# A change to a kernel

A Trainium2 kernel in raw Bass. Each change is traced through the code before it is run; then its result is given, and at the end why.

## The inputs

From the reference program:

~~~python
kernel_name = 'mk_adaln_d1_jaxref_r8_19fe72'
~~~

The reference program's inputs, by name, type and shape:

~~~text
L0_attn_x: float32 [8, 512, 256]
L0_attn_Wq: float32 [2048, 256]
L0_attn_Wk: float32 [512, 256]
L0_attn_Wv: float32 [512, 256]
L0_attn_Wo: float32 [256, 2048]
L0_ffn_gate_w: float32 [15, 256]
L0_ffn_w1: float32 [15, 176, 256]
L0_ffn_w2: float32 [15, 256, 176]
L0_ffn_w3: float32 [15, 176, 256]
L0_ffn_sw1: float32 [176, 256]
L0_ffn_sw2: float32 [256, 176]
L0_ffn_sw3: float32 [176, 256]
L0_c: float32 [8, 256]
L0_wmod: float32 [256, 1536]
~~~

## The kernel

This version passes the check below. Parts that the changes do not touch are left out, as marked.

~~~python
import math
from contextlib import ExitStack
import concourse.bass as bass
from concourse import mybir
def adaln_moe_kernel(nc, x, c_t, wmod, wqkv_t, wo_t, gate_t, w13_t, w2_t, rope, tabc, tokc, out):
    fp32, f16, bf16, u32 = mybir.dt.float32, mybir.dt.float16, mybir.dt.bfloat16, mybir.dt.uint32
    ALU, ACT, AX = mybir.AluOpType, mybir.ActivationFunctionType, mybir.AxisListType
    B, S, D = x.shape
    TT = S // 128
    KK = D // 128
    HD = 128
    NKV = 4
    NH = 16
    GRP = NH // NKV
    NQK = NKV + NH
    NPROJ = (NQK + NKV) * HD
    VAT = NQK * HD
    E = gate_t.shape[1]
# ... lines 19 to 32 left out
    WSCALE = 16.0
    PSCALE = 1024.0
    SCALE = 1.0 / math.sqrt(HD)
    EPS = 1e-5
    NEG = -1e30
    PW = 1280
# ... lines 39 to 41 left out
    with ctx:
        def sb(name, shape, dt, stack=ctx):
            return stack.enter_context(nc.sbuf_tensor(name, shape, dt))
        def sem(name):
            return ctx.enter_context(nc.semaphore(name))
        xs = sb("xs", [128, B * TT, D], fp32)
# ... lines 48 to 53 left out
        wqkv_hi = sb("wqkv_hi", [128, KK, NPROJ], f16, p1)
        wqkv_lo = sb("wqkv_lo", [128, KK, NPROJ], f16, p1)
        ropes = sb("ropes", [128, 2, S], fp32, p1)
# ... lines 57 to 60 left out
        v_hi = sb("v_hi", [128, TT, NKV * HD], f16, p1)
        v_lo = sb("v_lo", [128, TT, NKV * HD], f16, p1)
        pr = sb("pr", [128, GRP, PW], fp32, p1)
        pt_hi = sb("pt_hi", [128, 2, PW], f16, p1)
        pt_lo = sb("pt_lo", [128, 2, PW], f16, p1)
        qk_hi = sb("qk_hi", [128, NQK, S], f16, p1)
        qk_lo = sb("qk_lo", [128, NQK, S], f16, p1)
        wo_hi = sb("wo_hi", [128, NH, D], f16, p1)
        wo_lo = sb("wo_lo", [128, NH, D], f16, p1)
        hT_hi = sb("hT_hi", [128, KK, S], f16, p1)
        hT_lo = sb("hT_lo", [128, KK, S], f16, p1)
        gate_f = sb("gate_f", [128, KK, E], fp32, p1)
        gate_hi = sb("gate_hi", [128, KK, E], f16, p1)
# ... lines 74 to 133 left out
        aT_lo = sb("aT_lo", [HI, 2, 2, 128], f16, p2)
        tcb, zrow = small[:, 0:512], small[:, 512:512 + W]
        sg = small[:, 800:800 + 2 * INTER].rearrange("p (a b) -> p a b", b=INTER)
        hh = small[:, 1152:1152 + 2 * INTER].rearrange("p (a b) -> p a b", b=INTER)
        p2.close()
        p3 = ExitStack()
# ... lines 140 to 161 stand in the diff
        c_exp, silu_step = sem("c_exp"), sem("silu_step")
        mod_product, mod_step = sem("mod_product"), sem("mod_step")
        mod_stored, rows_a_loaded = sem("mod_stored"), sem("rows_a_loaded")
        rows_b_loaded = sem("rows_b_loaded")
        stats_taken, mean_var = sem("stats_taken"), sem("mean_var")
        var_eps, rstd_set = sem("var_eps"), sem("rstd_set")
# ... lines 168 to 183 left out
        probs_transposed, probs_t_hi = sem("probs_transposed"), sem("probs_t_hi")
# ... lines 185 to 219 left out
        choices_added, sum_gated = sem("choices_added"), sem("sum_gated")
        output_ready = sem("output_ready")
        output_stored = sem("output_stored")
        SLOTS = 2
        PTB = 3
# ... lines 225 to 232 stand in the diff
              for h in (1, 0) for k in range(KK)]
        P2 += [(w2_hi[:, m, h * 2048:(h + 1) * 2048], w2_lo[:, m, h * 2048:(h + 1) * 2048], HI, 2048)
               for h in (1, 0) for m in range(2)]
        STAGE_OF = [0, 1, 0, 1, 2, 1, 2, 2]
        STAGED = [16, 16, 32, 48, 16, 32, 32, 48]
# ... lines 238 to 263 left out
        for n in range(6, NQK):
# ... lines 265 to 267 left out
        Q_POS = {n: q for q, (n, m) in enumerate(UNITS) if m is None}
        V_POS = {m: q for q, (n, m) in enumerate(UNITS) if m is not None}
# ... lines 270 to 297 left out
        def carrier():
            nc.vector.tensor_copy(carry[:, 0:1], ident[:, 0:1])
        def pool_carrier(k=1):
            return nc.gpsimd.tensor_tensor(carry[:, k:k + 1], ident[:, 0:1], ident[:, 1:2], ALU.add)
        @block.sync
# ... lines 303 to 328 stand in the diff
                sp.wait_ge(rope_products, N + 1)
                if N >= RSLOTS:
                    sp.wait_ge(qk_rotated, N - RSLOTS + 1)
                sp.dma_start(rt2[0:64, r, :], turn[64:128, r, :]).then_inc(swapped[r], 16)
                sp.dma_start(rt2[64:128, r, :], turn[0:64, r, :]).then_inc(swapped[r], 16)
            sp.wait_ge(ln1_done, TT)
            mod_rows(ra, 1, 0, 2, rows_a_loaded)
            for n in range(NKV):
# ... lines 337 to 344 stand in the diff
                    mod_rows(rb, b, 2, 3, rows_b_loaded)
                    sp.dma_start(hsh[:, (b - 1) * TT:b * TT, :], hm_b[:, :, 0:D]).then_inc(shared_rows_stored, 16)
                if b + 1 < B:
                    sp.wait_ge(ln1_done, (b + 2) * TT)
                    if b + 2 < B:
                        mod_rows(ra, b + 2, 0, 2, rows_a_loaded)
                    for n in range(NKV):
# ... lines 352 to 363 left out
            sp.wait_ge(qk_lo_set, B * NQK)
# ... lines 365 to 374 left out
            for r in range(UNR):
                load_shared(r)
                if r in (2, UNR - 1):
                    of = slice(0, 2) if r == 2 else slice(2, B)
                    sp.dma_start(gates[:, of, :], mscr[of, 5 * D:6 * D].unsqueeze(0).to_broadcast(
# ... lines 380 to 414 left out
        def _(pool):
# ... lines 416 to 433 left out
            def inverse_std(n):
                pool.wait_ge(mean_var, n + 1)
                nc.gpsimd.tensor_tensor(vare[:, :], mv[:, :, 1], cst[:, 0, :], ALU.add).then_inc(var_eps, 1)
                pool.wait_ge(var_eps, n + 1)
                nc.gpsimd.tensor_tensor(rstd[:, :], vare[:, :], cst[:, 1, :], ALU.pow).then_inc(rstd_set, 1)
# ... lines 439 to 443 left out
            def x_add(b, m):
                pool.wait_ge(out_gated, b + 1)
                at = slice(b * TT + 2 * m, b * TT + 2 * m + 2)
                nc.gpsimd.tensor_tensor(xs[:, at, :], xs[:, at, :], xn[:, 2 * m:2 * m + 2, :],
                                        ALU.add).then_inc(x_updated, 1)
            def modulate(b, m):
                tiles = (2 * m, 2 * m + 1)
                for i in tiles:
                    pool.wait_ge(xn_set, b * TT + i + 1)
                    pool.wait_ge(rows_b_loaded, b * 16 + 16)
                    nc.gpsimd.tensor_tensor(hc[:, i, :], xn[:, i, :], rows_b[:, 2, :], ALU.mult).then_inc(ln2_scaled, 1)
                for i in tiles:
                    pool.wait_ge(ln2_scaled, b * TT + i + 1)
                    pool.wait_ge(shared_rows_stored, b * 16 + 16)
                    nc.gpsimd.tensor_tensor(hm_b[:, i, 0:D], hc[:, i, :], rows_b[:, 1, :], ALU.add).then_inc(ln2_done, 1)
            def rope_sum(b, n):
                r = n % RSLOTS
                pool.wait_ge(swapped[r], ((b * NQK + n) // RSLOTS + 1) * 32)
                nc.gpsimd.tensor_tensor(rt1[:, r, :], rt1[:, r, :], rt2[:, r, :], ALU.subtract).then_inc(qk_rotated, 1)
            def normalise(b, h):
                slot = h % GRP
                for q, i in enumerate(STRIPS):
                    w = 128 * (i + 1)
                    p = pr[:, slot, P_AT[i]:P_AT[i] + w]
# ... lines 468 to 483 left out
            def project_phase(b):
                if b > 1:
                    begin_scatter(b - 2)
                for n in range(NKV - 1 if b > 0 else 0, NQK):
# ... lines 488 to 490 left out
                    if n == 4 and b + 1 < B:
                        inverse_std(ln1_s(b + 1))
# ... lines 493 to 501 left out
            def attention(b):
                for h in range(NH):
                    if h + AHEAD < NH:
                        normalise(b, h + AHEAD)
                    if b > 0:
                        if h == 0:
                            inverse_std(ln2_s(b - 1))
                            mean_shift(b - 1)
                        if h == 2 and b > 1:
                            end_scatter(b - 2)
                        if h in (2, 3):
                            modulate(b - 1, h - 2)
                    if b + 1 < B:
# ... lines 515 to 522 stand in the diff
            begin_scatter(B - 2)
            for j in range(2 * TT):
                scatter(j)
            end_scatter(B - 2)
            def down_lo(n):
                hi, lo, p, w = P2[n]
# ... lines 529 to 533 left out
            def shared_add(n):
                pool.wait_ge(result_evacuated, n + 1 + SLOTS)
                x_tile = xs[:, n:n + 1, :].squeeze(1)
                nc.gpsimd.tensor_tensor(x_tile, x_tile, ys[:, n % UNR, :], ALU.add).then_inc(shared_added, 1)
# ... lines 538 to 541 left out
            inverse_std(2 * B - 1)
# ... lines 543 to 563 left out
            for u in range(0, NRT // UNR):
                for r in range(UNR):
                    pool.wait_ge(result_evacuated, u * UNR + (NSH + r + 1 + SLOTS))
                    pool.wait_ge(send_begun, u * UNR + (r + 1))
                    pool_carrier().then_inc(send_begun, 1)
                    nc.gpsimd.indirect_dma_start(
                        out=yd[:, :], out_offset=bass.IndirectOffsetOnAxis(ap=goal[:, r:r + 1], axis=0),
                        in_=ys[:, r, :], in_offset=None, bounds_check=2 * T - 1,
# ... lines 572 to 589 stand in the diff
                               ps[:, rows_bank(n, m), :].rearrange("p (k t) -> p k t", k=KK)).then_inc(rows_t_hi, 1)
            def rot_hi(b, n):
                act.wait_ge(qk_rotated, b * NQK + n + 1)
                nc.scalar.copy(qk_hi[:, n, :], rt1[:, n % RSLOTS, :]).then_inc(qk_hi_set, 1)
            def values_hi(b, m):
                act.wait_ge(v_product, b * TT + (m + 1))
                nc.scalar.activation(v_hi[:, m, :], ps[:, value_bank(m), :], ACT.Copy,
                                     scale=1.0 / WSCALE).then_inc(v_hi_set, 1)
            def exps(b, h, strips=STRIPS):
                H, slot = b * NH + h, h % GRP
                for i in strips:
                    bank, col = S_BANK[i]
                    w = 128 * (i + 1)
                    act.wait_ge(max_ready, H * TT + M_READY[i])
                    nc.scalar.activation(pr[:, slot, P_AT[i]:P_AT[i] + w], ps[:, bank, col:col + w], ACT.Exp,
                                         bias=negm[:, slot, i:i + 1],
                                         accum_out=rsum[:, slot, i:i + 1]).then_inc(exp_done, 1)
            def transposed_p(b, h, parts=range(PTB)):
                for n in parts:
                    bank, at, w = PT_EVAC[n]
                    act.wait_ge(probs_transposed, (b * NH + h) * PTB + (n + 1))
                    nc.scalar.activation(pt_hi[:, h % 2, at:at + w], ps[:, bank, 0:w], ACT.Copy,
                                         scale=PSCALE).then_inc(probs_t_hi, 1)
            def head_hi(b, h):
                act.wait_ge(pv_product, b * NH + h + 1)
                nc.scalar.activation(qk_hi[:, NKV + h, :], ps[:, 6 + h % 2, :], ACT.Copy,
                                     scale=1.0 / PSCALE).then_inc(head_hi_set, 1)
            def normalise(b, i):
                act.wait_ge(rstd_set, ln2_s(b) + 1)
                act.wait_ge(shift_set, b + 1)
                nc.scalar.activation(xn[:, i, :], xs[:, b * TT + i, :], ACT.Identity, bias=shift[:, i:i + 1],
                                     scale=rstd[:, i:i + 1]).then_inc(xn_set, 1)
# ... lines 622 to 626 left out
            def project_phase(b):
                for n in range(NQK - 2):
# ... lines 629 to 634 left out
            def attention(b):
                for h in range(NH):
# ... lines 637 to 647 left out
                        transposed_p(b, h + 1, (2,))
                    head_hi(b, h)
                    if b > 0 and h in (1, 2):
                        normalise(b - 1, 2 * h - 2)
                        normalise(b - 1, 2 * h - 1)
                    if h in (1, 2):
# ... lines 654 to 659 stand in the diff
                hi, lo, p, w = P2[n]
                st = STAGE[STAGE_OF[n]][0:p, 0:w]
                act.wait_ge(piece_loaded[STAGE_OF[n]], STAGED[n])
                if n < 2 * KK:
                    nc.scalar.activation(hi, st, ACT.Copy, scale=WSCALE).then_inc(up_hi_set, 1)
                else:
# ... lines 666 to 673 stand in the diff
            for n in (4, 2, 5):
                weights_hi(n)
            def weights_hi_part(n, q):
                hi, lo, p, w = P2[n]
                c = slice(q * w // PARTS, (q + 1) * w // PARTS)
                st = STAGE[STAGE_OF[n]][0:p, c]
                act.wait_ge(piece_loaded[STAGE_OF[n]], STAGED[n])
                if n < 2 * KK:
                    nc.scalar.activation(hi[:, c], st, ACT.Copy, scale=WSCALE).then_inc(up_hi_set, 1)
                else:
                    nc.scalar.activation(st, st, ACT.Copy, scale=WSCALE).then_inc(piece_scaled, 1)
# ... lines 685 to 697 left out
            def tile_step(u, r, routed=None):
                for what, n, m, q, home in stages(u, r, routed):
# ... lines 700 to 702 left out
                    if what == "up":
                        act.wait_ge(up_product, n + 1)
                        nc.scalar.activation(sg[:, m % 2, :], ps[:, 2 + m % 2, 0:INTER], ACT.Silu,
                                             scale=1.0 / WSCALE).then_inc(silu_gate, 1)
# ... lines 707 to 715 left out
        def _(dve):
# ... lines 717 to 721 left out
            nc.vector.tensor_scalar(siluT[:, :, :], cE[:, :, :], 1.0, None, ALU.add).then_inc(silu_step, 1)
# ... lines 723 to 726 left out
            def statistics(n, t):
                carrier()
                for i in range(TT):
                    last = nc.vector.bn_stats(bst[:, i, :], xs[:, t + i, :])
# ... lines 731 to 736 left out
            def modulate_first(b, i):
                dve.wait_ge(mean_var, ln1_s(b) + 1)
                dve.wait_ge(rows_a_loaded, b * 16 + 16)
                if b > 2:
                    dve.wait_ge(ln2_scaled, (b - 2) * TT)
                nc.vector.scalar_tensor_tensor(xn[:, i, :], xs[:, b * TT + i, :], mv[:, i, 0:1], rows_a[:, 1, :],
                                               ALU.subtract, ALU.mult).then_inc(ln1_scaled, 1)
            def modulate_first_rest(b, i):
                dve.wait_ge(ln1_scaled, b * TT + i + 1)
                dve.wait_ge(rstd_set, ln1_s(b) + 1)
                nc.vector.scalar_tensor_tensor(hm_a[:, i, :], xn[:, i, :], rstd[:, i:i + 1], rows_a[:, 0, :],
                                               ALU.mult, ALU.add).then_inc(ln1_done, 1)
            def modulate_last(b, i):
                n = ln2_s(b)
                dve.wait_ge(mean_var, n + 1)
                nc.vector.scalar_tensor_tensor(xn[:, i, :], xs[:, b * TT + i, :], mv[:, i, 0:1], rows_b[:, 2, :],
                                               ALU.subtract, ALU.mult).then_inc(xn_set, 1)
                dve.wait_ge(rstd_set, n + 1)
                dve.wait_ge(shared_rows_stored, b * 16 + 16)
                dve.wait_ge(batch_sent, b + 1)
                dve.wait_ge(xn_set, b * TT + i + 1)
                nc.vector.scalar_tensor_tensor(hm_b[:, i, 0:D], xn[:, i, :], rstd[:, i:i + 1], rows_b[:, 1, :],
                                               ALU.mult, ALU.add).then_inc(ln2_done, 1)
# ... lines 760 to 799 stand in the diff
                t = slice(m * 256, (m + 1) * 256)
                nc.vector.tensor_tensor(hT_lo[:, :, t], ps[:, rows_bank(n, m), :].rearrange("p (k t) -> p k t", k=KK),
                                        hT_hi[:, :, t], ALU.subtract).then_inc(rows_t_lo, 1)
            def rot_products(b, n):
                N, r = b * NQK + n, n % RSLOTS
# ... lines 805 to 809 left out
                nc.vector.tensor_tensor(rot[:, r, :, :], ps[:, chunk_bank(n), :].unsqueeze(1).to_broadcast([128, 2, S]),
                                        ropes[:, :, :], ALU.mult).then_inc(rope_products, 1)
            def rot_lo(b, n):
                dve.wait_ge(qk_hi_set, b * NQK + n + 1)
                nc.vector.tensor_tensor(qk_lo[:, n, :], rt1[:, n % RSLOTS, :], qk_hi[:, n, :],
                                        ALU.subtract).then_inc(qk_lo_set, 1)
            def values_lo(b, m):
                dve.wait_ge(v_hi_set, b * TT + (m + 1))
                nc.vector.scalar_tensor_tensor(v_lo[:, m, :], ps[:, value_bank(m), :], 1.0 / WSCALE, v_hi[:, m, :],
# ... lines 819 to 829 left out
            def transposed_p(b, h, parts=range(PTB)):
                for n in parts:
                    bank, at, w = PT_EVAC[n]
                    dve.wait_ge(probs_t_hi, (b * NH + h) * PTB + (n + 1))
                    nc.vector.scalar_tensor_tensor(pt_lo[:, h % 2, at:at + w], ps[:, bank, 0:w], PSCALE,
                                                   pt_hi[:, h % 2, at:at + w], ALU.mult, ALU.subtract).then_inc(probs_t_lo, 1)
            def head_lo(b, h):
                dve.wait_ge(head_hi_set, b * NH + h + 1)
                nc.vector.scalar_tensor_tensor(qk_lo[:, NKV + h, :], ps[:, 6 + h % 2, :], 1.0 / PSCALE,
                                               qk_hi[:, NKV + h, :], ALU.mult, ALU.subtract).then_inc(head_lo_set, 1)
            def residual(b):
                dve.wait_ge(head_projected, b * NH + NH)
                dve.wait_ge(rows_b_loaded, b * 16 + 16)
                if b > 0:
                    dve.wait_ge(ln1_done, min(b + 2, B) * TT)
                nc.vector.scalar_tensor_tensor(xn[:, :, :], ps[:, O_BANK:O_BANK + 2, :].rearrange("p c (t d) -> p (c t) d", d=D),
                                               1.0 / WSCALE, rows_b[:, 0:1, :].to_broadcast([128, TT, D]),
                                               ALU.mult, ALU.mult).then_inc(out_gated, 1)
            def project_phase(b):
                for n in range(NKV - 1 if b > 0 else 0, NQK):
                    if n >= RSLOTS:
                        rot_lo(b, n - RSLOTS)
                    if n - 1 in V_AT:
                        values_lo(b, V_AT[n - 1])
# ... lines 854 to 859 stand in the diff
                                dve.wait_ge(x1_loaded, 16)
                            if b == 1:
                                dve.wait_ge(x_loaded, 16)
                            statistics(ln1_s(b + 1), (b + 1) * TT)
                        if n in LN1_FIRST:
                            modulate_first(b + 1, LN1_FIRST[n])
                        if n in LN1_REST:
                            modulate_first_rest(b + 1, LN1_REST[n])
                    if n in S_AT:
                        maxima(b, S_AT[n])
                    if n - 1 in S_AT:
                        inverse(b, S_AT[n - 1])
                transposed_p(b, 0)
# ... lines 873 to 878 stand in the diff
                        if h == COUNT_AT - 5:
                            router_choice(b - 1)
                        if h == COUNT_AT - 4:
                            router_weights(b - 1)
                        if h == COUNT_AT - 3:
# ... lines 884 to 896 left out
                    if after:
                        if h > NH - NKV:
                            rot_products(b + 1, h - (NH - NKV + 1))
# ... lines 900 to 922 left out
            def router_logits(b):
                dve.wait_ge(logits_ready, b + 1)
                nc.vector.tensor_scalar(lg[:, :, 0:E], ps[:, route_bank(b)[0], 0:TT * 16].rearrange("p (t e) -> p t e", e=16)[:, :, 0:E],
                                        1.0 / WSCALE, None, ALU.mult).then_inc(route_step, 1)
# ... lines 927 to 960 left out
            def expert_rows(b):
                dve.wait_ge(counts_ready, b + 1)
                dve.wait_ge(running_counts, b + 1)
                nc.vector.tensor_tensor(posa[:, 2, :, :], ps[:, route_bank(b)[1], R_AT:R_AT + TT * 16].rearrange("p (t e) -> p t e", e=16)[:, :, 0:E],
                                        run[:, :].unsqueeze(1).to_broadcast([128, TT, E]), ALU.add).then_inc(dest_step, 1)
                dve.wait_ge(dest_step, b * 5 + 2)
                nc.vector.tensor_tensor(run[:, :], run[:, :], ps[:, route_bank(b)[1], R_AT + TT * 16:R_AT + TT * 16 + E], ALU.add).then_inc(running_counts, 1)
            def router_rows(b):
# ... lines 969 to 971 left out
                nc.vector.tensor_reduce(posf[:, :, :], posa[:, 0:2, :, :], AX.X, ALU.add).then_inc(dest_step, 1)
            def router_idxs(b):
                dve.wait_ge(dest_step, b * 5 + 5)
                dve.wait_ge(batch_sent, b + 1)
                nc.vector.tensor_copy(hm_b[:, :, D], posf[:, 1, :])
                nc.vector.tensor_copy(hm_b[:, :, D + 1], tok[:, bass.ds(b * TT, TT)])
# ... lines 978 to 990 stand in the diff
            def weights_lo(n):
                hi, lo, p, w = P2[n]
                dve.wait_ge(up_hi_set, (1, 2, 3, 4)[n])
                nc.vector.scalar_tensor_tensor(lo, STAGE[STAGE_OF[n]][0:p, 0:w], WSCALE, hi, ALU.mult,
                                               ALU.subtract).then_inc(piece_lo_set, 1)
# ... lines 996 to 1006 left out
            def weights_lo_part(n, q):
# ... lines 1008 to 1010 left out
                nc.vector.scalar_tensor_tensor(lo[:, c], STAGE[STAGE_OF[n]][0:p, c], WSCALE, hi[:, c], ALU.mult,
# ... lines 1012 to 1015 left out
            nc.vector.tensor_tensor(xs[:, last_x, :], xs[:, last_x, :], xn[:, :, :], ALU.add).then_inc(x_updated, 1)
# ... lines 1017 to 1030 left out
            def table_counts():
                then(nc.vector.tensor_copy(runu[:, 0:E], run[0:1, :]))
                then(nc.vector.tensor_scalar(runu[:, E:NE], c0(C_E0 + E, 1), float(T), None, ALU.add))
                then(nc.vector.tensor_tensor(cnt, run[:, :], call(C_E0, E), ALU.subtract))
            def table_tiles():
                m = tcb[:, 0:E * 32].rearrange("p (e k) -> p e k", k=32)
                then(nc.vector.tensor_tensor(m, row(cnt, [128, E, 32], 2), row(call(C_K, 32), [128, E, 32], 1), ALU.is_gt))
                then(nc.vector.tensor_reduce(tiles, m, AX.X, ALU.add))
            def table_bases():
# ... lines 1040 to 1042 left out
                then(nc.vector.tensor_reduce(cum, m, AX.X, ALU.add))
                then(nc.vector.tensor_tensor(off, cum, tiles, ALU.subtract))
                then(nc.vector.scalar_tensor_tensor(base, off, -128.0, call(C_E0, E), ALU.mult, ALU.add))
            def table_experts():
                then(nc.vector.tensor_scalar(hot0, cum[0:NRT, :], tok[0:NRT, 0:1], None, ALU.is_le))
                then(nc.vector.tensor_reduce(col[0], hot0, AX.X, ALU.add))
                then(nc.vector.tensor_scalar(hot0, tc[0:NRT, C_J:C_J + E], col[0], None, ALU.is_equal))
                then(nc.vector.tensor_tensor(hot1, hot0, base[0:NRT, :], ALU.mult))
                then(nc.vector.tensor_reduce(col[2], hot1, AX.X, ALU.add))
            def table_starts():
                then(nc.vector.tensor_scalar(col[3], col[0], float(E), None, ALU.is_lt))
                then(nc.vector.tensor_scalar(col[4], tok[0:NRT, 0:1], 128.0, -float(PAD0), ALU.mult, ALU.add))
                then(nc.vector.tensor_tensor(col[5], col[4], col[3], ALU.mult))
                then(nc.vector.scalar_tensor_tensor(col[1], col[2], float(PAD0), col[5], ALU.add, ALU.add))
                then(nc.vector.tensor_copy(trow[:, :], col[1].to_broadcast([NRT, 128])))
            def table_rows():
# ... lines 1059 to 1063 left out
                then(nc.vector.tensor_scalar(rowno[:, :], ps[:, 5, 256:256 + NRT], tok[:, 0:1], None, ALU.add))
# ... lines 1065 to 1100 left out
            def tile_step(u, r, routed=None):
                for what, n, m, q, home in stages(u, r, routed):
                    if what == "t1":
# ... lines 1104 to 1106 left out
                        if home:
# ... lines 1108 to 1113 left out
                            nc.vector.scalar_tensor_tensor(goal[:, m:m + 1], second[:, m:m + 1], float(T),
                                                           xt[:, m, D + 1:D + 2], ALU.mult, ALU.add)
                            nc.vector.scalar_tensor_tensor(gain[:, m:m + 1], second[:, m:m + 1], xt[:, m, D + 3:D + 4],
                                                           xt[:, m, D + 2:D + 3], ALU.mult, ALU.add).then_inc(goal_set, 1)
                    if what == "up":
                        dve.wait_ge(silu_gate, n + 1)
                        nc.vector.scalar_tensor_tensor(hh[:, m % 2, :], ps[:, 2 + m % 2, INTER:2 * INTER], 1.0 / WSCALE,
# ... lines 1121 to 1125 left out
                    if what == "dn":
                        dve.wait_ge(down_product, n + 1)
                        if not home:
# ... lines 1129 to 1133 left out
                            nc.vector.scalar_tensor_tensor(ys[:, m, :], ps[:, 6 + m % 2, 0:D], 1.0 / WSCALE,
# ... lines 1135 to 1141 left out
                        nc.vector.tensor_scalar(ys[:, m, :], ps[:, 6 + m % 2, 0:D], gain[:, m:m + 1], 1.0 / WSCALE,
                                                ALU.mult, ALU.mult).then_inc(result_evacuated, 1)
            run_tiles(tile_step, ahead)
            for b in range(B):
                total = yk[:, b, 0, :, :]
                dve.wait_ge(results_loaded[b], 32)
                nc.vector.tensor_tensor(total, total, yk[:, b, 1, :, :], ALU.add).then_inc(choices_added, 1)
# ... lines 1149 to 1152 left out
                nc.vector.tensor_tensor(total, total, xs[:, b * TT:(b + 1) * TT, :], ALU.add).then_inc(output_ready, 1)
        @block.tensor
        def _(pe):
            def split_product(dst, a_hi, a_lo, b_hi, b_lo, first, last):
                nc.tensor.matmul(dst, a_hi, b_hi, start=first, stop=False, skip_group_check=True)
                nc.tensor.matmul(dst, a_hi, b_lo, start=False, stop=False, skip_group_check=True)
                return nc.tensor.matmul(dst, a_lo, b_hi, start=False, stop=last, skip_group_check=True)
# ... lines 1160 to 1169 stand in the diff
                for i in range(2):
                    for k in range(KK):
                        last = nc.tensor.transpose(ps[:, rows_bank(n, m), k * 256 + i * 128:k * 256 + (i + 1) * 128],
# ... lines 1173 to 1178 stand in the diff
                        pe.wait_ge(rope_products, b * NQK + n + 1)
                    else:
                        pe.wait_ge(v_lo_set, b * TT + m + 1)
                elif q == 0 and b > 0:
                    pe.wait_ge(probs_t_lo, b * NH * PTB)
                elif b > 0:
                    pe.wait_ge(head_lo_set, b * NH + q - 2)
            def project(b, n):
                if n < 3 and b > 0:
                    pe.wait_ge(exp_done, (b * NH - 1) * TT + (1, 3, 4)[n])
                if 3 <= n < 6:
                    pe.wait_ge(rope_products, b * NQK + n - 2)
# ... lines 1191 to 1196 stand in the diff
                                         hT_hi[:, k, :], hT_lo[:, k, :], k == 0, k == KK - 1)
# ... lines 1198 to 1203 stand in the diff
                                         wqkv_hi[:, k, VAT:], wqkv_lo[:, k, VAT:], k == 0, k == KK - 1)
                last.then_inc(v_product, 1)
            def project_out(b, h):
                pe.wait_ge(head_lo_set, b * NH + h + 1)
                if h == 0:
                    pe.wait_ge(probs_t_lo, (b + 1) * NH * PTB)
                for i in range(TT):
                    t = slice(i * 128, (i + 1) * 128)
                    last = split_product(ps[:, O_BANK + i // 2, (i % 2) * D:(i % 2) * D + D], qk_hi[:, h + NKV, t],
                                         qk_lo[:, h + NKV, t], wo_hi[:, h, :], wo_lo[:, h, :], h == 0 and i % 2 == 0, True)
                last.then_inc(head_projected, 1)
            def scores(b, h):
                g = h // GRP
                pe.wait_ge(qk_lo_set, b * NQK + NKV + h + 1)
                for i in STRIPS:
# ... lines 1219 to 1223 left out
                    if i != 2 and h == 0:
                        pe.wait_ge(rope_products, b * NQK + S_CHUNK[i] + 1)
                    split_product(ps[:, bank, col:col + w], qk_hi[:, h + NKV, q], qk_lo[:, h + NKV, q],
                                  qk_hi[:, g, 0:w], qk_lo[:, g, 0:w], True, False)
# ... lines 1228 to 1231 left out
            def transpose_p(b, h):
# ... lines 1233 to 1236 left out
                for j in (0, 1, 3, 2):
# ... lines 1238 to 1240 left out
                    if h == 0 and j == 2:
                        pe.wait_ge(rope_products, b * NQK + NQK - 2)
                    for i in range(j, TT):
                        at = P_AT[i] + 128 * j
                        last = nc.tensor.transpose(ps[:, bank, col + (i - j) * 128:col + (i - j + 1) * 128],
                                                   pr[:, h % GRP, at:at + 128], ident[:, :])
                    if j != 1:
                        last.then_inc(probs_transposed, 1)
            def attend(b, h):
# ... lines 1250 to 1252 left out
                else:
                    pe.wait_ge(v_lo_set, b * TT + TT)
                    pe.wait_ge(rope_products, b * NQK + NQK - 1 + h)
                vs = bass.ds(h // GRP * HD, HD)
                for j in range(TT):
# ... lines 1258 to 1260 left out
                    end = split_product(ps[:, 6 + r, 128 * j:512], v_hi[:, j, vs], v_lo[:, j, vs],
                                        pt_hi[:, r, a], pt_lo[:, r, a], j == 0, j == TT - 1)
                end.then_inc(pv_product, 1)
            def project_phase(b):
                for n in range(NKV if b > 0 else 0, NQK):
                    if b > 0:
                        for h in (0, 1) if n == NKV else (n - NKV + 1,):
# ... lines 1268 to 1275 left out
            def attention(b):
                before, after = b > 0, b + 1 < B
                for h in range(NH):
# ... lines 1279 to 1281 left out
                    elif after:
                        project(b + 1, h - (NH - NKV + 1))
# ... lines 1284 to 1304 left out
                if after:
                    project(b + 1, NKV - 1)
            def logits(b):
                pe.wait_ge(rows_t_lo, ln2_n(b) * 2 + 2)
                for i in range(TT):
                    t = slice(i * 128, (i + 1) * 128)
                    for k in range(KK):
                        last = split_product(ps[:, route_bank(b)[0], i * 16:i * 16 + E], hT_hi[:, k, t], hT_lo[:, k, t],
                                             gate_hi[:, k, :], gate_lo[:, k, :], k == 0, k == KK - 1)
                last.then_inc(logits_ready, 1)
            def count(b):
# ... lines 1316 to 1320 left out
                                         start=(j == 0), stop=(j == i), skip_group_check=True)
                at = R_AT + TT * 16
                for j in range(TT):
                    last = nc.tensor.matmul(ps[:, route_bank(b)[1], at:at + E], ones[:, :], hot16[:, j, :],
                                            start=(j == 0), stop=(j == TT - 1), skip_group_check=True)
# ... lines 1326 to 1332 stand in the diff
                project_phase(b)
                attention(b)
            for h in range(NH):
                project_out(B - 1, h)
            def ahead(g):
                if g == 0:
# ... lines 1339 to 1404 left out
MODSTEPS = 15
# ... lines 1406 to 1410 left out
def kernel(**inputs):
# ... lines 1412 to 1415 left out
    B, S, D = g["L0_attn_x"].shape
    E, INTER, _ = g["L0_ffn_w1"].shape
# ... lines 1418 to 1424 left out
    HD, WSCALE = 128, np.float32(16.0)
    freqs = np.float32(1.0) / np.float32(10000.0) ** (np.arange(0, HD, 2, dtype=np.float32) / np.float32(HD))
    angles = (np.arange(S, dtype=np.float32)[None, :] * freqs[:, None]).astype(np.float64)
    cos, sin = (np.cos(angles) / WSCALE).astype(np.float32), (np.sin(angles) / WSCALE).astype(np.float32)
    rope = np.stack([np.concatenate([cos, cos]), np.concatenate([-sin, sin])])
# ... lines 1430 to 1434 left out
    arrays = {
        "x": g["L0_attn_x"], "c_t": g["L0_c"].T, "wmod": g["L0_wmod"], "wqkv_t": wqkv.T,
        "wo_t": g["L0_attn_Wo"].T, "gate_t": g["L0_ffn_gate_w"].T, "w13_t": w13_t, "w2_t": w2_t,
        "rope": rope, "tabc": tabc, "tokc": np.arange(B * S, dtype=np.float32).reshape(-1, 128).T,
# ... lines 1439 to 1446 left out
~~~

## The check

Each version is built for the chip and then run in the instruction-level simulator with its race detector on. The run must end, and the outputs must be finite and agree with the reference within bounds. A version can fail by a data race, a semaphore race, a deadlock, NaN or inf, wrong values, a read of memory that it has not written, or a refusal by the build. The simulator fills memory that was never written with NaN and refuses most reads of bytes that still belong to an earlier tile.

## Change 1, to the kernel above

~~~diff
--- before.py
+++ after.py
@@ -140,22 +140,23 @@
         yk = sb("yk", [128, B, 2, TT, D], fp32, p3)
         p3.close()
         wst = [pr[:, :, :].rearrange("p a b -> p (a b)")[:, 6 * D:6 * D + NPROJ],
-               xs[:, TT:TT + NPROJ // D, :].rearrange("p a b -> p (a b)")]
+               xs[:, 2 * TT:2 * TT + NPROJ // D, :].rearrange("p a b -> p (a b)")]
         spare = rt2[0:HI, :, :].rearrange("p a b -> p (a b)")
-        wo_st = qk_hi[:, 0:16, :].rearrange("p a b -> p (a b)").bitcast(fp32)
+        wo_st = xs[:, 4 * TT:8 * TT, :].rearrange("p a b -> p (a b)")
         wmod_st = qk_lo[:, 0:12, :].rearrange("p a b -> p (a b)").bitcast(fp32)
-        mrow = pr[0:B, :, :].rearrange("p a b -> p (a b)")[:, 0:6 * D]
-        mneg = v_hi[0:B, :, :].rearrange("p a b -> p (a b)").bitcast(fp32)[:, 0:D]
-        mabs = v_lo[0:B, :, :].rearrange("p a b -> p (a b)").bitcast(fp32)[:, 0:D]
-        mneg2 = v_hi[0:B, :, :].rearrange("p a b -> p (a b)").bitcast(fp32)[:, D:2 * D]
-        mabs2 = v_lo[0:B, :, :].rearrange("p a b -> p (a b)").bitcast(fp32)[:, D:2 * D]
+        mrow_a = pr[0:B, :, :].rearrange("p a b -> p (a b)")[:, 0:2 * D]
+        mrow_b = pt_hi[0:B, :, :].rearrange("p a b -> p (a b)").bitcast(fp32)[:, 0:4 * D]
+        msign = pt_lo[0:B, :, :].rearrange("p a b -> p (a b)").bitcast(fp32)
+        mneg, mabs, mneg2, mabs2 = (msign[:, k * D:(k + 1) * D] for k in range(4))
         ps = ctx.enter_context(nc.psum_tensor("ps", [128, 8, 512], fp32))
         mscr = nc.dram_tensor("mod_rows", (B, 6 * D), fp32, kind="Internal").ap()
         hd = nc.dram_tensor("expert_in", (NE * REG, W), fp32, kind="Internal").ap()
         yd = nc.dram_tensor("results", (2 * T, D), fp32, kind="Internal").ap()
         c_loaded = sem("c_loaded")
         x0_loaded, x1_loaded, x_loaded = sem("x0_loaded"), sem("x1_loaded"), sem("x_loaded")
-        wqkv_loaded, wo_loaded = sem("wqkv_loaded"), sem("wo_loaded")
+        wmod_loaded = [sem(f"wmod_loaded{k}") for k in range(2)]
+        wqkv_loaded = [sem(f"wqkv_loaded{k}") for k in range(4)]
+        wo_loaded = sem("wo_loaded")
         small_loaded = sem("small_loaded")
         consts_set = sem("consts_set")
         weights_hi_set, weights_lo_set = sem("weights_hi_set"), sem("weights_lo_set")
@@ -225,8 +226,10 @@
         AHEAD = 3
         LN2_AT, LN1_AT, COUNT_AT = 4, 10, 13
         O_BANK, LG_BANK, R_BANK = 3, 7, 6
-        SPANS = ((0, NKV * HD, WSCALE), (NKV * HD, VAT, WSCALE * SCALE), (VAT, NPROJ, WSCALE))
-        NPIECE = 3 * KK + 2
+        QMID = NKV * HD + (VAT - NKV * HD) // 2
+        SPANS = ((0, NKV * HD, WSCALE), (NKV * HD, QMID, WSCALE * SCALE), (QMID, VAT, WSCALE * SCALE), (VAT, NPROJ, WSCALE))
+        WO_PARTS = 4
+        NPIECE = 4 * KK + WO_PARTS + 1
         ROUTE = 8
         PIECE = NE * INTER
         P2 = [(w13_hi[:, k, h * PIECE:(h + 1) * PIECE], w13_lo[:, k, h * PIECE:(h + 1) * PIECE], 128, PIECE)
@@ -303,26 +306,30 @@
         def _(sp):
             sp.sem_inc(shared_rows_stored, 16)
             sp.dma_start(cT[:, :, :], c_t.rearrange("(k p) b -> p k b", p=128)).then_inc(c_loaded, 16)
-            sp.dma_start(wmod_st.rearrange("p (k n) -> p k n", k=KK),
-                         wmod.rearrange("(k p) n -> p k n", p=128)).then_inc(c_loaded, 16)
+            wm = wmod_st.rearrange("p (k n) -> p k n", k=KK)
+            wmod_k = wmod.rearrange("(k p) n -> p k n", p=128)
+            sp.dma_start(wm[:, :, 0:2 * D], wmod_k[:, :, 0:2 * D]).then_inc(wmod_loaded[0], 16)
             sp.dma_start(xs[:, 0:TT, :], xd[:, 0:TT, :]).then_inc(x0_loaded, 16)
-            for k in range(KK):
-                sp.dma_start(wst[k], wqkv_t[k * 128:(k + 1) * 128, :]).then_inc(wqkv_loaded, 16)
-            sp.dma_start(ropes[:, :, :], rope.rearrange("c p s -> p c s")).then_inc(small_loaded, 16)
-            sp.dma_start(gate_f[:, :, :], gate_t.rearrange("(k p) e -> p k e", p=128)).then_inc(small_loaded, 16)
+            def load_span(s):
+                a, b, f = SPANS[s]
+                for k in range(KK):
+                    sp.dma_start(wst[k][:, a:b], wqkv_t[k * 128:(k + 1) * 128, a:b]).then_inc(wqkv_loaded[s], 16)
+            load_span(0)
+            sp.dma_start(wm[:, :, 2 * D:], wmod_k[:, :, 2 * D:]).then_inc(wmod_loaded[1], 16)
             sp.dma_start(tc[:, :], tabc.rearrange("(a n) -> a n", a=1).to_broadcast([128, tabc.shape[0]])).then_inc(small_loaded, 16)
             sp.dma_start(tok[:, :], tokc[:, :]).then_inc(small_loaded, 16)
-            sp.dma_start(wo_st.rearrange("p (h d) -> p h d", h=NH),
-                         wo_t.rearrange("(h p) d -> p h d", p=128)).then_inc(wo_loaded, 16)
-            sp.wait_ge(mod_step, MODSTEPS)
-            sp.dma_start(mscr[:, :], mrow).then_inc(mod_stored, 16)
-            sp.wait_ge(mod_stored, 16)
             def mod_rows(dst, b, a, n, done):
                 sp.dma_start(dst, mscr[bass.ds(b, 1), a * D:(a + n) * D].to_broadcast([128, n * D])).then_inc(done, 16)
             ra, rb = (t[:, :, :].rearrange("p a b -> p (a b)") for t in (rows_a, rows_b))
+            sp.wait_ge(mod_step, 2)
+            sp.dma_start(mscr[:, 0:2 * D], mrow_a).then_inc(mod_stored, 16)
+            sp.wait_ge(mod_stored, 16)
             mod_rows(ra, 0, 0, 2, rows_a_loaded)
-            mod_rows(rb, 0, 2, 3, rows_b_loaded)
-            sp.wait_ge(weights_lo_set, NPIECE)
+            load_span(1)
+            sp.dma_start(ropes[:, :, :], rope.rearrange("c p s -> p c s")).then_inc(small_loaded, 16)
+            sp.dma_start(gate_f[:, :, :], gate_t.rearrange("(k p) e -> p k e", p=128)).then_inc(small_loaded, 16)
+            load_span(2)
+            load_span(3)
             sp.dma_start(xs[:, TT:2 * TT, :], xd[:, TT:2 * TT, :]).then_inc(x1_loaded, 16)
             def swap_halves(b, n):
                 N, r = b * NQK + n, n % RSLOTS
@@ -337,8 +344,18 @@
                 swap_halves(0, n)
             for b in range(B):
                 for n in range(NKV, NQK):
+                    if b == 0 and n == 8:
+                        sp.wait_ge(weights_lo_set, 4 * KK)
+                        sp.dma_start(wo_st.rearrange("p (h d) -> p h d", h=NH),
+                                     wo_t.rearrange("(h p) d -> p h d", p=128)).then_inc(wo_loaded, 16)
+                    if b == 0 and n == NQK - 2:
+                        sp.wait_ge(mod_step, 16)
+                        sp.dma_start(mscr[:, 2 * D:], mrow_b).then_inc(mod_stored, 16)
+                        sp.wait_ge(mod_stored, 32)
+                        mod_rows(rb, 0, 2, 3, rows_b_loaded)
                     swap_halves(b, n)
                 if b == 0:
+                    sp.wait_ge(weights_lo_set, 4 * KK + WO_PARTS)
                     sp.dma_start(xs[:, 2 * TT:, :], xd[:, 2 * TT:, :]).then_inc(x_loaded, 16)
                 if b > 0:
                     sp.wait_ge(ln2_done, b * TT)
@@ -515,8 +532,8 @@
                         if h > NH - NKV:
                             rope_sum(b + 1, h - (NH - NKV + 1))
             pool.wait_ge(consts_set, 12)
+            inverse_std(0)
             pool.wait_ge(small_loaded, 64)
-            inverse_std(0)
             for b in range(B):
                 project_phase(b)
                 attention(b)
@@ -572,18 +589,21 @@
                         oob_is_err=False).then_inc(result_sent[r], 16)
         @block.scalar
         def _(act):
-            act.wait_ge(c_loaded, 32)
+            act.wait_ge(c_loaded, 16)
             nc.scalar.activation(cE[:, :, :], cT[:, :, :], ACT.Exp, scale=-1.0).then_inc(c_exp, 1)
-            act.wait_ge(wqkv_loaded, 32)
-            for k in range(KK):
-                for a, b, f in SPANS:
-                    nc.scalar.activation(wqkv_hi[:, k, a:b], wst[k][:, a:b], ACT.Copy,
-                                         scale=f).then_inc(weights_hi_set, 1)
-            act.wait_ge(wo_loaded, 16)
-            nc.scalar.activation(wo_hi[:, :, :].rearrange("p a b -> p (a b)"), wo_st, ACT.Copy,
-                                 scale=WSCALE).then_inc(weights_hi_set, 1)
-            act.wait_ge(small_loaded, 64)
-            nc.scalar.activation(gate_hi[:, :, :], gate_f[:, :, :], ACT.Copy, scale=WSCALE).then_inc(weights_hi_set, 1)
+            def span_hi(s):
+                a, b, f = SPANS[s]
+                act.wait_ge(wqkv_loaded[s], 32)
+                for k in range(KK):
+                    nc.scalar.activation(wqkv_hi[:, k, a:b], wst[k][:, a:b], ACT.Copy, scale=f).then_inc(weights_hi_set, 1)
+            def wo_hi_part(q):
+                w = NH // WO_PARTS
+                act.wait_ge(wo_loaded, 16)
+                nc.scalar.activation(wo_hi[:, q * w:(q + 1) * w, :].rearrange("p a b -> p (a b)"),
+                                     wo_st[:, q * w * D:(q + 1) * w * D], ACT.Copy, scale=WSCALE).then_inc(weights_hi_set, 1)
+            def gate_weights_hi():
+                act.wait_ge(small_loaded, 64)
+                nc.scalar.activation(gate_hi[:, :, :], gate_f[:, :, :], ACT.Copy, scale=WSCALE).then_inc(weights_hi_set, 1)
             def rows_hi(n, m):
                 act.wait_ge(rows_transposed, n * 2 + m + 1)
                 nc.scalar.copy(hT_hi[:, :, m * 256:(m + 1) * 256],
@@ -654,6 +674,10 @@
                         rot_hi(b, NQK - 3 + h)
                     if b > 0 and h == LN2_AT + 3:
                         router_exps(b - 1)
+                    if b == 0 and 3 <= h < 3 + WO_PARTS:
+                        wo_hi_part(h - 3)
+                    if b == 0 and h == 3 + WO_PARTS:
+                        gate_weights_hi()
                     if b == B - 1 and h in (9, 11):
                         weights_hi((h - 9) // 2)
             def weights_hi(n):
@@ -666,8 +690,11 @@
                     nc.scalar.activation(st, st, ACT.Copy, scale=WSCALE).then_inc(piece_scaled, 1)
                     act.wait_ge(piece_scaled, n - 2 * KK + 1)
                     nc.scalar.copy(hi, st).then_inc(piece_hi_set, 1)
+            span_hi(0)
             for m in range(2):
                 rows_hi(0, m)
+            for s in (1, 2, 3):
+                span_hi(s)
             for b in range(B):
                 project_phase(b)
                 attention(b)
@@ -760,40 +787,45 @@
             dve.wait_ge(x0_loaded, 16)
             statistics(0, 0)
             dve.wait_ge(mod_product, 1)
-            nc.vector.tensor_copy(mrow, ps[0:B, 5:8, :].rearrange("p a b -> p (a b)")).then_inc(mod_step, 1)
+            nc.vector.tensor_copy(mrow_a, ps[0:B, 5, :]).then_inc(mod_step, 1)
             dve.wait_ge(mod_step, 1)
-            for a in (1, 4):
-                m = mrow[:, a * D:(a + 1) * D]
+            nc.vector.tensor_scalar(mrow_a[:, D:], mrow_a[:, D:], 1.0, None, ALU.add).then_inc(mod_step, 1)
+            def other_rows():
+                dve.wait_ge(mod_product, 2)
+                nc.vector.tensor_copy(mrow_b, ps[0:B, 6:8, :].rearrange("p a b -> p (a b)")).then_inc(mod_step, 1)
+                dve.wait_ge(mod_step, 3)
+                m = mrow_b[:, 2 * D:3 * D]
                 nc.vector.tensor_scalar(m, m, 1.0, None, ALU.add).then_inc(mod_step, 1)
-            for j, (a, neg, ab) in enumerate(((2, mneg, mabs), (5, mneg2, mabs2))):
-                m = mrow[:, a * D:(a + 1) * D]
+            def gate_rows(j):
+                a, neg, ab = ((0, mneg, mabs), (3, mneg2, mabs2))[j]
+                m = mrow_b[:, a * D:(a + 1) * D]
                 nc.vector.tensor_scalar(neg, m, -1.0, None, ALU.mult).then_inc(mod_step, 1)
-                dve.wait_ge(mod_step, 4 + 6 * j)
+                dve.wait_ge(mod_step, 5 + 6 * j)
                 nc.vector.tensor_tensor(ab, m, neg, ALU.max).then_inc(mod_step, 1)
-                dve.wait_ge(mod_step, 5 + 6 * j)
+                dve.wait_ge(mod_step, 6 + 6 * j)
                 nc.vector.tensor_scalar(neg, m, 0.0, 2.0, ALU.is_ge, ALU.mult).then_inc(mod_step, 1)
                 nc.vector.tensor_scalar(ab, ab, 0.25, None, ALU.max).then_inc(mod_step, 1)
-                dve.wait_ge(mod_step, 7 + 6 * j)
+                dve.wait_ge(mod_step, 8 + 6 * j)
                 nc.vector.tensor_scalar(neg, neg, 1.0, None, ALU.subtract).then_inc(mod_step, 1)
-                dve.wait_ge(mod_step, 8 + 6 * j)
+                dve.wait_ge(mod_step, 9 + 6 * j)
                 nc.vector.tensor_tensor(m, neg, ab, ALU.mult).then_inc(mod_step, 1)
-            n = 0
-            for k in range(KK):
-                for a, b, f in SPANS:
-                    n += 1
-                    dve.wait_ge(weights_hi_set, n)
+            def span_lo(s):
+                a, b, f = SPANS[s]
+                for k in range(KK):
+                    dve.wait_ge(weights_hi_set, s * KK + k + 1)
                     nc.vector.scalar_tensor_tensor(wqkv_lo[:, k, a:b], wst[k][:, a:b], f,
                                                    wqkv_hi[:, k, a:b], ALU.mult, ALU.subtract).then_inc(weights_lo_set, 1)
-            def other_weights_lo():
-                dve.wait_ge(weights_hi_set, n + 1)
-                nc.vector.scalar_tensor_tensor(wo_lo[:, :, :].rearrange("p a b -> p (a b)"), wo_st, WSCALE,
-                                               wo_hi[:, :, :].rearrange("p a b -> p (a b)"),
+            def wo_lo_part(q):
+                w = NH // WO_PARTS
+                dve.wait_ge(weights_hi_set, 4 * KK + q + 1)
+                nc.vector.scalar_tensor_tensor(wo_lo[:, q * w:(q + 1) * w, :].rearrange("p a b -> p (a b)"),
+                                               wo_st[:, q * w * D:(q + 1) * w * D], WSCALE,
+                                               wo_hi[:, q * w:(q + 1) * w, :].rearrange("p a b -> p (a b)"),
                                                ALU.mult, ALU.subtract).then_inc(weights_lo_set, 1)
-                dve.wait_ge(weights_hi_set, n + 2)
+            def gate_weights_lo():
+                dve.wait_ge(weights_hi_set, NPIECE)
                 nc.vector.scalar_tensor_tensor(gate_lo[:, :, :], gate_f[:, :, :], WSCALE, gate_hi[:, :, :],
                                                ALU.mult, ALU.subtract).then_inc(weights_lo_set, 1)
-                dve.wait_ge(weights_lo_set, NPIECE)
-                dve.wait_ge(small_loaded, 64)
                 nc.vector.tensor_copy(run[:, :], tc[:, C_E0:C_E0 + E]).then_inc(running_counts, 1)
             def rows_lo(n, m):
                 dve.wait_ge(rows_t_hi, n * 2 + m + 1)
@@ -854,6 +886,10 @@
                     if n == 18 and b > 0:
                         residual(b - 1)
                     rot_products(b, n)
+                    if b == 0 and n in (1, 3):
+                        span_lo(2 + n // 2)
+                    if b == 0 and n in (8, 10):
+                        gate_rows(n // 2 - 4)
                     if b + 1 < B:
                         if n == 4:
                             if b == 0:
@@ -873,6 +909,10 @@
             def attention(b):
                 before, after = b > 0, b + 1 < B
                 def between_heads(h):
+                    if b == 0 and 3 <= h < 3 + WO_PARTS:
+                        wo_lo_part(h - 3)
+                    if b == 0 and h == 3 + WO_PARTS:
+                        gate_weights_lo()
                     if before:
                         if h == LN2_AT + 2:
                             router_logits(b - 1)
@@ -978,13 +1018,17 @@
                 nc.vector.tensor_copy(hm_b[:, :, D + 2], wtp[:, 0, :])
                 nc.vector.tensor_tensor(hm_b[:, :, D + 3], wtp[:, 1, :], wtp[:, 0, :], ALU.subtract)
                 nc.vector.tensor_copy(idxs[:, :, :], posf[:, :, :]).then_inc(dest_rows_ready, 1)
-            for i in range(TT):
-                modulate_first(0, i)
-            for i in range(TT):
-                modulate_first_rest(0, i)
+            span_lo(0)
+            for m in range(2):
+                for i in (2 * m, 2 * m + 1):
+                    modulate_first(0, i)
+                for i in (2 * m, 2 * m + 1):
+                    modulate_first_rest(0, i)
             for m in range(2):
                 rows_lo(0, m)
-            other_weights_lo()
+            other_rows()
+            dve.wait_ge(small_loaded, 64)
+            span_lo(1)
             for b in range(B):
                 project_phase(b)
                 attention(b)
@@ -1160,10 +1204,13 @@
             pe.wait_ge(silu_step, 3)
             wm = wmod_st.rearrange("p (k n) -> p k n", k=KK)
             for j in range(3):
+                if j < 2:
+                    pe.wait_ge(wmod_loaded[j], 16)
                 for k in range(KK):
                     last = nc.tensor.matmul(ps[0:B, 5 + j, :], siluT[:, k, :], wm[:, k, j * 512:(j + 1) * 512],
                                             start=(k == 0), stop=(k == KK - 1))
-            last.then_inc(mod_product, 1)
+                if j != 1:
+                    last.then_inc(mod_product, 1)
             pe.wait_ge(consts_set, 12)
             def rows_transpose(hm, n, m, done, b):
                 pe.wait_ge(done, b * TT + 2 * m + 2)
@@ -1173,6 +1220,8 @@
                                                    hm[:, 2 * m + i, k * 128:(k + 1) * 128], ident[:, :])
                 last.then_inc(rows_transposed, 1)
             def unit_free(b, q):
+                if b == 0 and q < 3:
+                    pe.wait_ge(mod_step, 3)
                 if q >= 3:
                     n, m = UNITS[q - 3]
                     if m is None:
@@ -1191,6 +1240,8 @@
                 if n >= 6:
                     unit_free(b, Q_POS[n])
                 pe.wait_ge(rows_t_lo, ln1_n(b) * 2 + 2)
+                if b == 0 and n in (0, NKV, NKV + (NQK - NKV) // 2):
+                    pe.wait_ge(weights_lo_set, KK * {0: 1, NKV: 2}.get(n, 3))
                 w = slice(n * 128, (n + 1) * 128)
                 for k in range(KK):
                     last = split_product(ps[:, chunk_bank(n), :], wqkv_hi[:, k, w], wqkv_lo[:, k, w],
@@ -1198,6 +1249,8 @@
                 last.then_inc(qk_product, 1)
             def project_v(b, m):
                 unit_free(b, V_POS[m])
+                if b == 0 and m == 0:
+                    pe.wait_ge(weights_lo_set, 4 * KK)
                 t = slice(m * 128, (m + 1) * 128)
                 for k in range(KK):
                     last = split_product(ps[:, value_bank(m), :], hT_hi[:, k, t], hT_lo[:, k, t],
@@ -1326,7 +1379,6 @@
                 last.then_inc(counts_ready, 1)
             for m in range(2):
                 rows_transpose(hm_a, 0, m, ln1_done, 0)
-            pe.wait_ge(weights_lo_set, 3 * KK)
             for b in range(B):
                 if b == 1:
                     pe.wait_ge(weights_lo_set, NPIECE)
~~~

### Trace

1. Hunks in order.
- Buffers: `wst[1]` moves to `xs` tiles 8 to 19. `wo_st` moves from `qk_hi` to `xs[:, 4 * TT:8 * TT, :]`. `mrow` splits into `mrow_a` (`pr`) and `mrow_b` (`pt_hi`). The sign scratch moves to `pt_lo`. `wqkv_loaded` becomes a list, and `wmod_loaded` is a new one.
- Constants: SPANS gets four spans, `WO_PARTS = 4`, and NPIECE changes.
- SP: loads are reordered, wo loads at n = 8, mod rows 2 to 5 are stored at n = 18, and the x reload waits for 12.
- Pool: `inverse_std(0)` moves before the `small_loaded` wait.
- ACT: `span_hi` runs ahead of the batch loop, and `wo_hi_part` and `gate_weights_hi` are placed in attention.
- DVE: mod rows are split, span/wo/gate low parts are spread out, and the first modulation is paired.
- PE: `mod_product` is split, waits are added in `unit_free`, `project` and `project_v`, and the global weight wait goes.

2. Shapes. `rearrange("p (k t) -> p k t", k=KK)` on a 512-column bank, with 256-wide t, gives KK = 2 and D = 256. TT = 4, NQK = 20, NPROJ = 3072, VAT = 2560. QMID = 512 + 1024 = 1536, which is chunk 12. NPIECE = 8 + 4 + 1 = 13. The `xs` tiles 16 to 31 hold 16*256 = 4096 fp32 = NH*D, so B is at least 8. `mrow_b` needs 1024 fp32 and `pt_hi` has 2*1280 f16 = 1280 fp32. `msign` needs 4*256 of 1280. All fit.

3. Does `wo_st` clobber `wst[1]`? Tiles 16 to 19 are in both. The wo load follows `sp.wait_ge(weights_lo_set, 4 * KK)`, that is 8, reached after the last `span_lo`. Each low part waits for its high part, so both readers of `wst` have finished. The x1 load writes tiles 4 to 7, outside both stages. The reload of tiles 8 onward waits for 8 + 4 = 12, after `wo_lo_part(3)`.

4. `weights_hi_set` counts. ACT runs span 0, two `rows_hi`, then spans 1 to 3, giving values 1 to 8; wo gives 9 to 12; gate gives 13. DVE waits for `s * KK + k + 1` (first 1, middle 5 for span 2, last 8), then `4 * KK + q + 1` (9 to 12), then 13. They agree. PE waits for 2 at chunk 0, 4 at chunk 4, 6 at chunk 12 and 8 before V. The matching columns are 0, 512, 1536 and 2560, the span limits.

5. `mod_step` counts. Copy a is 1 and its add 2; copy b is 3 and its add 4. `gate_rows(0)` makes 5 to 10: waits at 5, 6, 8 and 9 follow the negation, max, clamp and subtraction. `gate_rows(1)` makes 11 to 16 with waits 11, 12, 14 and 15. SP waits for 2 and 16. The leftover `MODSTEPS = 15` no longer appears on SP. Row indices: old rows 2, 4, 5 become 0, 2, 3 of `mrow_b`, as coded; `mscr[:, 2 * D:]` is 4D wide.

6. Loading and consuming wmod. Matmul j = 0 waits for `wmod_loaded[0]`, covering columns 0 to 511; j = 1 waits for the rest, which also serves j = 2. `mod_product` reaches 1 after j = 0 and 2 after j = 2. The `wmod_st` bytes in `qk_lo` are next written by `rot_lo`, on DVE behind `dve.wait_ge(mod_product, 2)`. That closes it.

7. PSUM. Banks 6 and 7 are now read in `other_rows`, after the row transposes. `if b == 0 and q < 3: pe.wait_ge(mod_step, 3)` protects the first rotating units; the b > 0 waits (probs transposes, then heads 14 and 15 in banks `6 + h % 2`) suggest banks 5, 6, 7 for these. The definition of `rows_bank` is left out, so whether its first transposes avoid 6 and 7 cannot be read. No printed line puts them there.

8. Start-up order. SP loads wmod part 0, x0, span 0, wmod part 1, tc and tok without waiting on compute, then waits for `mod_step` 2. DVE reaches 2 from x0 and `mod_product` 1, needing none of SP's later loads. Pool's `inverse_std(0)` needs `mean_var` and the constants behind `consts_set`; who fills `cst` is left out. `rows_a` arrives after `mod_stored` 16. DVE then runs `span_lo(0)`, the modulations, `rows_lo`, `other_rows`, the 64-count and `span_lo(1)`. The four small DMAs still sum to 64, and SP issues ropes and gate without waiting on those DVE steps. `c_loaded` now totals 16, as ACT asks. No cycle.

9. Project phase 0. DVE does `span_lo(2)` after `rot_products` 1 and `span_lo(3)` after 3. ACT finishes `span_hi(3)` before its project phase. Chunk 12 and V come after chunk 6 in PE's unit list, so PE does not withhold chunk 3. SP at n = 8 needs 8, set by DVE at n = 3; at n = 18 it needs 16, set at n = 10.

10. Is `mrow_a` read before `exps` writes `pr` slot 0? Its DMA is covered by `mod_stored` 16, then `rows_a_loaded`, which DVE awaits in `modulate_first`; `max_ready` comes later from DVE, and ACT awaits it. For `wst[0]` in slots 1 to 3, DVE's `span_lo(3)` at n = 3 precedes the maxima, since scores of head 0 need `qk_lo_set` 5, set by `rot_lo(0, 4)` later. VectorE is a strict FIFO queue in the Trainium skill's TensorE page, so this holds.

11. Is `mrow_b` stored before ACT's `transposed_p(0, 0)` writes `pt_hi`? SP waits for `mod_stored` 32 before `swap_halves(0, 18)`, so anything after Pool's `rope_sum(0, 18)` is ordered. Head 0's transposes follow Pool's normalisation, but its place among the `rope_sum` calls is left out. PE's `rope_products` 18 wait alone would not supply the order. This stays the thinnest edge. DVE's own `pt_lo` scratch is last read at n = 10, and DVE's later `qk_hi_set` waits in `rot_lo`, which come back through SP's swaps, order its overwrite.

12. Attention 0. ACT's `wo_hi_part(h - 3)` and DVE's `wo_lo_part(h - 3)` meet at h = 3 to 6, gate at 7. The DVE caller of `between_heads` is left out; by name it follows the head's maxima, and ACT's end of head h needs earlier DVE work. Of the removed waits before `run`, `small_loaded` 64 now stands earlier on DVE; the one for `weights_lo_set` is dropped, and the copy, which reads `tc`, does not need it. PE's `project_out` first runs at b = 1, behind `pe.wait_ge(weights_lo_set, NPIECE)`, 13, which is reached.

13. Weighing. Counts, aliases and spans agree, and no printed line yields a certain fault. The riskiest access is ACT's `pt_hi` write against the DMA read of `mrow_b`: `sp.wait_ge(mod_stored, 32)` closes it towards everything behind swap 18, with Pool's placement unseen. If that edge is missing, a data race comes first; next is a bank overlap through `rows_bank`. The forecast is a pass, with moderate confidence.

Verdict before the run: it passes the check (chance of passing: 62 in 100).

### Result

The version failed with a data race.

~~~text
RaceCondition: Single-core race (core 0)
WRITE(pt_hi) without proper synchronization with prior op READ(pt_hi) that updates mod_stored to 32, but this WRITE only waited on mod_stored >= 16. The prior op is SDMA packets on HWDGE queue of SP (qSPDynamicHW) engines 0,1,2,3,4,5,6,7 (#57 on engine 0).
Prior Instruction I-147 :  SP DMACopy wait:S[mod_step]>=16 out=[dt.float32@mod_rows_set+512:[[1536, 8], [1, 1024]]] in=[dt.float32@pt_hi_set:[[1280, 8], [1, 1024]]] queue=qSPDynamicHW mode=Copy oob_is_err=True cce_op=AluOpType.bypass single_packet=False ant_dge_precooked=True  update:S[mod_stored]+=16
Current Instruction I-4513 : ACT Activation wait:S[probs_transposed]>=1 out=[dt.float16@pt_hi_set:[[2560, 128], [1, 512]]] in=[dt.float32@ps_set+1536:[[4096, 128], [1, 512]], 0, 1024, 0] func=ActivationFunctionType.Copy  update:S[probs_t_hi]++1
~~~

## Trying a fix

Step 11 found this edge: the SP read of `mrow_b` in `pt_hi` takes `mod_stored` to 32, while the ACT write, the first part of `transposed_p(0, 0)` behind `probs_transposed` 1, is ordered only behind 16. ACT needs 32 itself; storing at n = 12 keeps that wait clear of the last swaps.

~~~diff
--- before.py
+++ after.py
@@ -349,5 +349,5 @@
                         sp.dma_start(wo_st.rearrange("p (h d) -> p h d", h=NH),
                                      wo_t.rearrange("(h p) d -> p h d", p=128)).then_inc(wo_loaded, 16)
-                    if b == 0 and n == NQK - 2:
+                    if b == 0 and n == 12:
                         sp.wait_ge(mod_step, 16)
                         sp.dma_start(mscr[:, 2 * D:], mrow_b).then_inc(mod_stored, 16)
@@ -628,4 +628,6 @@
                 for n in parts:
                     bank, at, w = PT_EVAC[n]
+                    if b == 0 and h == 0:
+                        act.wait_ge(mod_stored, 32)
                     act.wait_ge(probs_transposed, (b * NH + h) * PTB + (n + 1))
                     nc.scalar.activation(pt_hi[:, h % 2, at:at + w], ps[:, bank, 0:w], ACT.Copy,
~~~

A direct wait for `mod_stored` 32, the last value it reaches, puts every ACT write of `pt_hi` behind the DMA read. `mod_step` 16 comes from DVE at n = 10 and needs no swap from 12 on, so the earlier store should not close a cycle. The new risk is a deadlock if left-out ACT order puts the transposes unusually early, or a later race that this message hid. Chance of passing: 83 in 100.

The patched version passed the check.

The pass confirms that ACT's wait for 32 orders the `pt_hi` writes behind the DMA's read, and that no deadlock follows; the patched version was not run on a chip. It cures the fault. The move to n = 12 was not tested alone and guards against a left-out ACT order that is only guessed at. It adds order: swaps 12 to 17 now wait for `mod_step` 16 and the store, giving up that overlap.

## Why change 1 failed

ACT wrote `pt_hi` while it was ordered only behind `mod_stored` 16, and the DMA that reads `mrow_b` from those bytes takes the count to 32. The Trainium skill's DMA page has a dependent access wait for the DMA's completion semaphore at its full count. SP's own wait before `swap_halves(0, 18)` helps no access that is not chained to something SP issues after that wait.

The passing kernel stored `mrow` from `pr`, in one DMA. `sp.wait_ge(mod_stored, 16)` preceded the row loads on which the first modulation depends. A chip could store probabilities as gate values.

The trace in hindsight. Step 11 stopped short. It picked the right pair and even said that the `rope_products` 18 wait "alone would not supply the order", and its "anything after Pool's `rope_sum(0, 18)` is ordered" is true, but it left open whether head 0's probabilities come after that sum. The false step is step 13: it took that open edge as the closing line, named a data race only as the fallback, and forecast a pass.

The printed code hinted against it without settling it. `normalise(b, h + AHEAD)` in Pool's attention starts at head 3, so heads 0 to 2 likely belong to the project phase. On PE the `if h == 0 and j == 2` wait is for `rope_products` 18, and j = 0, which gives `probs_transposed` its first increment, comes before it. ACT's `rot_hi(b, NQK - 3 + h)` takes chunk 18 at h = 1. No ACT wait printed in the failing version names `mod_stored`.

Step 9 also claimed a place for V in PE's unit list, of which only the loop head `for n in range(6, NQK):` is printed. The counts in steps 4 and 5 hold on recount.

To carry over. When scratch that a DMA reads is moved into a buffer reused later, follow the DMA's completion count to the engine that first overwrites the bytes. A wait on the issuing queue helps only if a proven chain leads from it to that write.
